# A change to a kernel

A Trainium2 kernel in raw Bass. Each change is traced through the code before it is run; then its result is given, and at the end why.

## The inputs

From the reference program:

~~~python
kernel_name = 'mk_decoder_preln_d2_seqx_r4_310a38'
~~~

The reference program's inputs, by name, type and shape:

~~~text
x: float32 [2, 1024, 256]
ctx_1024: float32 [2, 154, 256]
mask_SxS2_bk0: bool [1024, 154]
L0_attn_norm_g: float32 [256]
L0_attn_norm_b: float32 [256]
L0_attn_qw: float32 [256, 256]
L0_attn_kw: float32 [256, 256]
L0_attn_vw: float32 [256, 256]
L0_attn_ow: float32 [256, 256]
L0_attn_ob: float32 [256]
L0_attn_ffn_norm_g: float32 [256]
L0_attn_ffn_norm_b: float32 [256]
L0_attn_w1: float32 [512, 256]
L0_attn_b1: float32 [512]
L0_attn_w2: float32 [256, 512]
L0_attn_b2: float32 [256]
L0_xattn_w_q: float32 [256, 256]
L0_xattn_w_k: float32 [256, 256]
L0_xattn_w_v: float32 [256, 256]
L0_xattn_w_o: float32 [256, 256]
L0_ffn_rhs: float32 [256, 256]
L1_attn_Wq: float32 [256, 256]
L1_attn_Wk: float32 [256, 256]
L1_attn_Wv: float32 [256, 512]
L1_attn_Wg: float32 [256, 512]
L1_attn_gk_w1: float32 [256, 16]
L1_attn_gk_w2: float32 [16, 256]
L1_attn_gk_b: float32 [256]
L1_attn_Wo: float32 [512, 256]
L1_attn_rms_w: float32 [128]
L1_xattn_wq: float32 [256, 256]
L1_xattn_wk: float32 [256, 256]
L1_xattn_wv: float32 [256, 256]
L1_xattn_wo: float32 [256, 256]
L1_ffn_w1: float32 [1024, 256]
L1_ffn_conv_w: float32 [1024, 1, 3]
L1_ffn_conv_b: float32 [1024]
L1_ffn_w2: float32 [256, 1024]
~~~

## The kernel

This version passes the check below. Parts that the changes do not touch are left out, as marked.

~~~python
from contextlib import ExitStack
import math
import numpy as np
import concourse.bass as bass
from concourse import mybir
F32 = mybir.dt.float32
BF16 = mybir.dt.bfloat16
U8 = mybir.dt.uint8
ALU = mybir.AluOpType
ACT = mybir.ActivationFunctionType
AXX = mybir.AxisListType.X
P = 128
B, T, D = 2, 1024, 256
N = B * T
NT = N // P
BLK = 512
NB = N // BLK
SUB = BLK // P
KD = D // P
H, DH = 16, 16
NP = H // 2
# ... lines 22 to 36 left out
ONE = 1
def gammas():
    g = np.exp(np.linspace(math.log(1 / 32), math.log(1 / 512), H).astype(np.float32)).astype(np.float32)
# ... lines 40 to 92 left out
    def link(self, ins):
        self.n += 1
        ins.then_inc(self.sem, 1)
        self.eng.wait_ge(self.sem, self.off + (self.base + self.n) + ONE)
# ... lines 97 to 113 left out
def tokens(i, s=0, n=1, width=D):
    return bass.ds(i * (SUB * width) + s * width, n * width)
def normalise(nc, R, dve, i, xn, last_sem):
    for s in range(SUB):
        ins = nc.vector.tensor_scalar(
            xn[:, s * D:(s + 1) * D], R.x[:, tokens(i, s)],
            R.mv[:, bass.ds(i * (2 * SUB) + 2 * s, 1)], R.rstd[:, bass.ds(i * SUB + s, 1)],
# ... lines 121 to 130 left out
def block_stats(nc, R, chain, carrier, i):
# ... lines 132 to 139 left out
    chain.link(nc.vector.tensor_scalar(R.mv[:, bass.ds(i * (2 * SUB), 2 * SUB)], R.st_mv[:, :], 1.0, None, ALU.mult))
def rstd_stage(nc, R, name, loaded=False):
    R.sem.next_stage()
    with ExitStack() as ctx:
        var_ready = R.sem(f"{name}_var_ready")
        own = R.sem(f"{name}_own")
        rstd_done = R.sem(f"{name}_rstd_done")
        block = ctx.enter_context(nc.Block())
        @block.vector
        def _(dve):
            if loaded:
                dve.wait_ge(R.s_w, R.all_w)
                dve.wait_ge(R.s_r, R.all_r)
                dve.wait_ge(R.s_c, FIRST_DMAS)
            nc.vector.tensor_scalar(R.rv[:, :], R.mv[:, :].rearrange("p (t c) -> p t c", c=2)[:, :, 1],
                                    EPS, None, ALU.add).then_inc(own, 1)
            dve.wait_ge(own, 1 + ONE)
            nc.vector.reciprocal(R.rv[:, :], R.rv[:, :]).then_inc(var_ready, 1)
        @block.scalar
        def _(act):
            act.wait_ge(var_ready, 1 + ONE)
            nc.scalar.activation(R.rstd[:, :], R.rv[:, :], ACT.Sqrt).then_inc(rstd_done, 1)
def load_stage(nc, R, A):
    R.sem.next_stage()
    with ExitStack() as ctx:
        own = R.sem("load_own")
        shift_rows = ctx.enter_context(nc.sbuf_tensor("shift_rows", [16, 4 * PAIR], F32))
        carrier = R.sem("load_carrier")
        block = ctx.enter_context(nc.Block())
        @block.gpsimd
        def _(pool):
            pool.wait_ge(R.s_c, FIRST_DMAS)
            nc.gpsimd.tensor_copy(R.ident_b[:, :], R.t["ident"][:, :])
            nc.gpsimd.tensor_copy(R.shift_rows[0:16, :], shift_rows[:, :])
        @block.sync
        def _(sp):
            for b in range(B):
                sp.dma_start(R.x[:, b * (NT // B) * D:(b + 1) * (NT // B) * D].rearrange("p (t d) -> p t d", d=D),
                             A["x"][b, :, :].rearrange("(t p) d -> p t d", p=P)).then_inc(R.s_x[b], 16)
# ... lines 179 to 184 stand in the diff
            for b in range(B):
                dve.wait_ge(R.s_x[b], 16)
                with dve.Fori(0, NB // B) as i:
# ... lines 188 to 197 stand in the diff
        def sem(n):
            return (R.sem(f"{name}_{n}"))
        def sb(n, w):
            return ctx.enter_context(nc.sbuf_tensor(f"{name}_{n}", [P, w], F32))
        own, moments_ready, groups_ready, var_ready, rstd_ready = (
            sem(n) for n in ("own", "moments_ready", "groups_ready", "var_ready", "rstd_ready"))
        cmv, gin, gm, tmp, gr = sb("cmv", 8), sb("gin", 8), sb("gm", 8), sb("tmp", 4), sb("gr", 4)
        ps = ctx.enter_context(nc.psum_tensor(f"{name}_ps", [P, 512], F32))
        block = ctx.enter_context(nc.Block())
        v = lambda t: t[:, :].rearrange("p (q c) -> p q c", c=2)
        @block.vector
        def _(dve):
            chain = Chain(dve, own)
            chain.begin(0, 15)
            for q in range(4):
                chain.link(nc.vector.bn_aggr(cmv[:, 2 * q:2 * q + 2], R.cst[:, 12 * q:12 * q + 12]))
            chain.link(nc.vector.tensor_tensor(v(gin)[:, :, 1], v(cmv)[:, :, 0], v(cmv)[:, :, 0], ALU.mult))
            chain.link(nc.vector.tensor_tensor(v(gin)[:, :, 1], v(gin)[:, :, 1], v(cmv)[:, :, 1], ALU.add))
            nc.vector.tensor_copy(v(gin)[:, :, 0], v(cmv)[:, :, 0]).then_inc(moments_ready, 1)
            dve.wait_ge(groups_ready, 1 + ONE)
            chain.link(nc.vector.tensor_copy(gm[:, :], ps[:, 0:8]))
            chain.link(nc.vector.tensor_tensor(tmp[:, :], v(gm)[:, :, 0], v(gm)[:, :, 0], ALU.mult))
            chain.link(nc.vector.tensor_tensor(tmp[:, :], v(gm)[:, :, 1], tmp[:, :], ALU.subtract))
            chain.link(nc.vector.tensor_scalar(tmp[:, :], tmp[:, :], EPS, None, ALU.add))
            nc.vector.reciprocal(tmp[:, :], tmp[:, :]).then_inc(var_ready, 1)
            dve.wait_ge(rstd_ready, 1 + ONE)
            for k in range(KD):
                chain.link(nc.vector.tensor_scalar(gr[:, 2 * k:2 * k + 2], gr[:, 2 * k:2 * k + 2],
                                                   gn[:, k:k + 1], None, ALU.mult))
            chain.link(nc.vector.tensor_tensor(tmp[:, :], v(gm)[:, :, 0], gr[:, :], ALU.mult))
            wide = lambda t: t.unsqueeze(2).to_broadcast([P, 4, 2])
            chain.link(nc.vector.tensor_copy(R.g_scale[:, :].rearrange("p (q c) -> p q c", c=2), wide(gr[:, :])))
            for k in range(KD):
                ins = nc.vector.tensor_scalar(
                    R.g_shift[:, 4 * k:4 * k + 4].rearrange("p (q c) -> p q c", c=2),
                    tmp[:, 2 * k:2 * k + 2].unsqueeze(2).to_broadcast([P, 2, 2]), -1.0, gn[:, 2 + k:3 + k],
                    ALU.mult, ALU.add)
            chain.link(ins)
        @block.tensor
        def _(pe):
            pe.wait_ge(moments_ready, 1 + ONE)
            nc.tensor.matmul(ps[:, 0:8], R.t["group_mean"][:, :], gin[:, :], start=True, stop=True).then_inc(groups_ready, 1)
        @block.scalar
        def _(act):
            act.wait_ge(var_ready, 1 + ONE)
            nc.scalar.activation(gr[:, :], tmp[:, :], ACT.Sqrt).then_inc(rstd_ready, 1)
def to_channels_stage(nc, R, A):
    R.sem.next_stage()
    with ExitStack() as ctx:
        def sem(n):
            return (R.sem(f"ch_{n}"))
        xn_ready, y_saved, turned, xt_saved, own, carrier = (sem(n) for n in ("xn_ready", "y_saved", "turned", "xt_saved", "own", "carrier"))
        xn = ctx.enter_context(nc.sbuf_tensor("ch_xn", [P, SUB * D], F32))
        ps = ctx.enter_context(nc.psum_tensor("ch_ps", [P, 2, 512], F32))
# ... lines 252 to 258 stand in the diff
                dve.wait_ge(turned, i * 2 + ONE)
                dve.wait_ge(y_saved, i + ONE)
                normalise(nc, R, dve, i, xn, xn_ready)
            def channel_stats(i):
                dve.wait_ge(xt_saved, i * 2 + 2 + ONE)
                carried(dve, carrier)
                for k in range(KD):
                    ins = nc.vector.bn_stats(R.cst[:, bass.ds(i * 6 + k * 24, 6)], R.xt[:, bass.ds(i * BLK + k * N, BLK)])
                ins.then_inc(own, 1)
            normal(0)
            with dve.Fori(0, NB - 1) as i:
                normal(i + 1)
                channel_stats(i)
            channel_stats(NB - 1)
        @block.gpsimd
        def _(pool):
            pool.wait_ge(R.s_c, FIRST_DMAS)
            with pool.Fori(0, NB) as i:
                pool.wait_ge(xn_ready, i + 1 + ONE)
                nc.gpsimd.tensor_tensor(
                    R.y[:, tokens(i, 0, SUB)].rearrange("p (s d) -> p s d", d=D),
                    xn[:, :].rearrange("p (s d) -> p s d", d=D),
                    R.t["ob"][:, :].unsqueeze(1).to_broadcast([P, SUB, D]), ALU.add).then_inc(y_saved, 1)
        @block.tensor
        def _(pe):
            pe.wait_ge(R.s_c, FIRST_DMAS)
            with pe.Fori(0, NB) as i:
                pe.wait_ge(xn_ready, i + 1 + ONE)
                for k in range(KD):
                    pe.wait_ge(xt_saved, i * 2 + ONE)
                    for s in range(SUB):
                        ins = nc.tensor.transpose(ps[:, k, s * P:(s + 1) * P], xn[:, s * D + k * P:s * D + (k + 1) * P], R.t["ident"][:, :])
                    ins.then_inc(turned, 1)
        @block.scalar
        def _(act):
            with act.Fori(0, NB) as i:
                for k in range(KD):
                    act.wait_ge(turned, i * 2 + k + 1 + ONE)
                    nc.scalar.activation(R.xt[:, bass.ds(i * BLK + k * N, BLK)], ps[:, k, :], ACT.Copy).then_inc(xt_saved, 1)
RET_HEAD = "X J R K0".split()
RET_CHUNKS = "S0 O0 K1 A0 S1 Y0 O1 K2 T0 A1 S2 Y1 O2 K3 T1 A2 S3 Y2 O3 T2 A3".split()
RET_TURN = "X J Y3 T3 R K0 B".split()
RET_TAIL = "Y3 T3 B".split()
def retention_stage(nc, R):
    R.sem.next_stage()
    with ExitStack() as ctx:
        def sem(n):
            return (R.sem(f"ret_{n}"))
        def sb(n, w):
            return ctx.enter_context(nc.sbuf_tensor(f"ret_{n}", [P, w], F32))
        (xg_ready, q_ready, qk_ready, q_saved, k_saved, qd_ready, qn_ready, qroot_ready, kv_ready, ktok_saved, kroot_ready, v_ready,
         s_ready, a_ready, o_ready, o_saved, su_ready, state_ready, y_ready, y_made, yt_ready, yt_saved, y_kept, upd_own, own, rk_own, rq_own, carrier) = (
            sem(n) for n in "xg_ready q_ready qk_ready q_saved k_saved qd_ready qn_ready qroot_ready kv_ready ktok_saved kroot_ready v_ready "
            "s_ready a_ready o_ready o_saved su_ready state_ready y_ready y_made yt_ready yt_saved y_kept upd_own own rk_own rq_own carrier".split())
# ... lines 313 to 326 left out
        def schedule(eng):
            for st in RET_HEAD:
                yield st[0], 0, 0, 0
            with eng.Fori(0, NB - 1) as i:
                for st in RET_CHUNKS + RET_TURN:
                    s = int(st[1:] or 0)
                    ii = i + 1 if st in ("X", "J", "R", "K0") else i
                    yield st[0], s, ii, ii * SUB + s
            for st in RET_CHUNKS + RET_TAIL:
                s = int(st[1:] or 0)
                yield st[0], s, NB - 1, (NB - 1) * SUB + s
        @block.vector
        def _(dve):
            dve.wait_ge(R.s_r, R.all_r)
# ... lines 341 to 343 left out
            for st, s, i, c in schedule(dve):
                b = s % 2
                if st == "X":
                    dve.wait_ge(kv_ready, i * SUB + ONE)
                    for k in range(KD):
                        ins = nc.vector.tensor_scalar(
                            xg[:, k * BLK:(k + 1) * BLK], R.xt[:, bass.ds(i * BLK + k * N, BLK)],
                            R.g_scale[:, bass.ds(i + k * 4, 1)], R.g_shift[:, bass.ds(i + k * 4, 1)], ALU.mult, ALU.add)
                    ins.then_inc(xg_ready, 1)
                    dve.wait_ge(state_ready, i * (SUB + 1) + ONE)
                    nc.vector.tensor_scalar(state[:, :], state[:, :], W["keep"][:, bass.ds(i, 1)], None, ALU.mult).then_inc(state_ready, 1)
# ... lines 355 to 360 left out
                elif st == "R":
# ... lines 362 to 365 left out
                    nc.vector.reciprocal(rq[:, :], rq[:, :]).then_inc(rq_own, 1)
                elif st == "K":
# ... lines 368 to 371 left out
                    nc.vector.reciprocal(rk[:, :], rk[:, :]).then_inc(rk_own, 1)
# ... lines 373 to 404 left out
                elif st == "B":
                    dve.wait_ge(yt_saved, i * SUB + SUB + ONE)
                    carried(dve, carrier)
                    for k in range(KD):
                        ins = nc.vector.bn_stats(R.cst[:, bass.ds(i * 6 + k * 24, 6)], R.xt[:, bass.ds(i * BLK + k * N, BLK)])
                    ins.then_inc(own, 1)
        @block.gpsimd
        def _(pool):
            pool.wait_ge(R.s_r, R.all_r)
# ... lines 414 to 426 left out
        def _(pe):
            pe.wait_ge(R.s_r, R.all_r)
            for st, s, i, c in schedule(pe):
                b = s % 2
                if st == "J":
                    pe.wait_ge(xg_ready, i + 1 + ONE)
# ... lines 433 to 480 left out
                elif st == "A":
# ... lines 482 to 496 left out
                    pe.wait_ge(yt_saved, c + ONE)
                    for kk in range(KD):
                        ins = nc.tensor.matmul(ps[:, Y, 0:D], ot[:, kk * P:(kk + 1) * P], W["ow"][:, kk * D:(kk + 1) * D],
                                               start=(kk == 0), stop=(kk == KD - 1))
                    ins.then_inc(y_ready, 1)
                elif st == "T":
                    pe.wait_ge(y_made, c + 1 + ONE)
                    for k in range(KD):
                        ins = nc.tensor.transpose(ps[:, Y, k * P:(k + 1) * P], ynew[:, k * P:(k + 1) * P], W["ident"][:, :])
                    ins.then_inc(yt_ready, 1)
        @block.scalar
        def _(act):
            for st, s, i, c in schedule(act):
                if st == "J":
                    act.wait_ge(s_ready, i * SUB + ONE)
                    act.wait_ge(qd_ready, i + ONE)
                    act.wait_ge(q_ready, i + 1 + ONE)
                    nc.scalar.activation(qt[:, :].rearrange("p (k n) -> p k n", k=KD), ps[:, 0:2, :], ACT.Copy)
                    nc.scalar.activation(qsq[:, :].rearrange("p (k n) -> p k n", k=KD), ps[:, 0:2, :], ACT.Square).then_inc(q_saved, 1)
                elif st == "R":
                    act.wait_ge(qn_ready, i + 1 + ONE)
                    act.wait_ge(rq_own, 2 * i + ONE)
                    nc.scalar.activation(qroot[:, :], ps[:, Y, 0:SUB], ACT.Sqrt).then_inc(qroot_ready, 1)
                elif st == "K":
                    act.wait_ge(kv_ready, c + 1 + ONE)
                    act.wait_ge(su_ready, c + ONE)
                    act.wait_ge(v_ready, c + ONE)
                    nc.scalar.activation(ktok[:, :], ps[:, KV, 0:D], ACT.Copy)
                    nc.scalar.activation(ksq[:, :], ps[:, KV, 0:D], ACT.Square, accum_out=kn2[:, 0:1]).then_inc(ktok_saved, 1)
                    act.wait_ge(ktok_saved, c + 1 + ONE)
                    nc.scalar.activation(kroot[:, :], kn2[:, :], ACT.Sqrt).then_inc(kroot_ready, 1)
                elif st == "A":
                    act.wait_ge(o_ready, c + 1 + ONE)
                    act.wait_ge(y_ready, c + ONE)
                    nc.scalar.activation(ot[:, :], ps[:, O, 0:D], ACT.Copy).then_inc(o_saved, 1)
                elif st == "T":
                    act.wait_ge(yt_ready, c + 1 + ONE)
# ... lines 534 to 540 stand in the diff
        def sem(n):
            return (R.sem(f"ffn_{n}"))
        def sb(n, w):
            return ctx.enter_context(nc.sbuf_tensor(f"ffn_{n}", [P, w], F32))
        xg_ready, h_ready, act_ready, out_ready, xy_added, x_done, own, carrier = (
            sem(n) for n in "xg_ready h_ready act_ready out_ready xy_added x_done own carrier".split())
        HB = BLK // 2
        xg, hs = ([sb(f"{n}{h}", w) for h in range(2)] for n, w in (("xg", KD * HB), ("hs", 4 * HB)))
        ps = ctx.enter_context(nc.psum_tensor("ffn_ps", [P, 8, 512], F32))
        OUT = 4
        W = R.t
# ... lines 552 to 561 stand in the diff
        @block.vector
# ... lines 563 to 576 stand in the diff
                    if h == 1:
                        dve.wait_ge(x_done, i * 2 + 2 + ONE)
                        chain.begin(i, 3)
                        block_stats(nc, R, chain, carrier, i)
        @block.gpsimd
        def _(pool):
            with pool.Fori(0, NB) as i:
                pool.wait_ge(xg_ready, i * 2 + 1 + ONE)
                nc.gpsimd.tensor_tensor(R.x[:, tokens(i, 0, SUB)], R.x[:, tokens(i, 0, SUB)], R.y[:, tokens(i, 0, SUB)],
                                        ALU.add).then_inc(xy_added, 1)
        @block.tensor
        def _(pe):
            for st, h, i, n in schedule(pe):
                if st == "H":
                    pe.wait_ge(xg_ready, n + 1 + ONE)
                    for m in range(4):
                        if m == 0:
                            pe.wait_ge(act_ready, before(n) + ONE)
                        for k in range(KD):
# ... lines 596 to 602 stand in the diff
                        for m in range(4):
                            ins = nc.tensor.matmul(ps[:, OUT + h, s * D:(s + 1) * D], hs[h][:, m * HB + s * P:m * HB + (s + 1) * P],
                                                   W["w2"][:, m * D:(m + 1) * D], start=(m == 0), stop=(m == 3))
                    ins.then_inc(out_ready, 1)
        @block.scalar
        def _(act):
            for st, h, i, n in schedule(act):
                if st == "H":
                    act.wait_ge(h_ready, n + 1 + ONE)
                    act.wait_ge(out_ready, before(n) + ONE)
                    for m in range(4):
                        ins = nc.scalar.activation(hs[h][:, m * HB:(m + 1) * HB], ps[:, 2 * h + m // 2, (m % 2) * HB:(m % 2 + 1) * HB],
                                                   ACT.Silu, bias=W["b1"][:, m:m + 1])
                    ins.then_inc(act_ready, 1)
ROW0 = (0, MT[0], MT[0] + MT[1])
PROLOGUE = "X Q M0 M1 M2 M3 M4 M5 M6 M7 P".split()
UNITS = ("T0 T1 Q N0 T2 N1 M0 T3 N2 M1 T4 N3 M2 T5 M3 O W0 T6 M4 T7 M5 T8 M6 T9 M7 W1 T10 T11 F P W2".split(),
         "X T0 T1 N0 T2 N1 Q T3 N2 M0 T4 N3 M1 T5 M2 W0 T6 M3 T7 M4 T8 M5 T9 M6 W1 T10 M7 T11 F P W2".split())
EPILOGUE = "N0 N1 N2 N3 O".split()
def xattn_stage(nc, R, layer):
    zero_mask = layer == 0
    L = f"xa{layer}_"
    R.sem.next_stage()
    with ExitStack() as ctx:
        def sem(n):
            return (R.sem(L + n))
        def sb(n, w, dt=F32):
            return ctx.enter_context(nc.sbuf_tensor(L + n, [P, w], dt))
        (xn_ready, turned, xt_saved, c_copied, q_ready, q_saved, k_ready, k_saved, v_ready, v_saved,
         sc_ready, sc_copied, zero_found, sc_made, max_made, parts_ready, mt_ready, mt_saved, s_ready, nz_ready, t_ready,
         e_ready, w_ready, od_ready, o_saved, out_ready, x_done, mask_ready, mask_own, parts_own, o_own, tail_own,
         carrier, pool_carrier) = (
            sem(n) for n in "xn_ready turned xt_saved c_copied q_ready q_saved k_ready k_saved v_ready v_saved "
            "sc_ready sc_copied zero_found sc_made max_made parts_ready mt_ready mt_saved s_ready nz_ready t_ready "
            "e_ready w_ready od_ready o_saved out_ready x_done mask_ready mask_own parts_own o_own tail_own "
            "carrier pool_carrier".split())
        xn, xt, cs = sb("xn", SUB * D), sb("xt", KD * BLK), sb("cs", KD * PAIR)
# ... lines 640 to 657 left out
        def schedule(eng):
            def unit(i, kk, first=False, last=False):
                for st in UNITS[kk]:
                    letter, n = st[0], int(st[1:] or 0)
                    if letter in "XQMP":
                        ii, half = i + kk, 1 - kk
                        if last:
                            continue
                    elif letter in "NO":
                        ii, half = i - 1 + kk, 1 - kk
                        if first:
                            continue
                    else:
                        ii, half = i, kk
                    yield letter, n, ii, half, ii * 2 + half
            for st in PROLOGUE:
                yield st[0], int(st[1:] or 0), 0, 0, 0
            yield from unit(0, 0, first=True)
            with eng.Fori(0, NB - 1) as i:
                yield from unit(i, 1)
                yield from unit(i + 1, 0)
            yield from unit(NB - 1, 1, last=True)
            for st in EPILOGUE:
                yield st[0], int(st[1:] or 0), NB - 1, 1, NB * 2 - 1
        @block.vector
        def _(dve):
# ... lines 684 to 693 left out
            for st, n, i, kk, u in schedule(dve):
# ... lines 695 to 747 left out
                elif st == "N":
# ... lines 749 to 757 left out
                    quotients.link(nc.vector.reciprocal(rd[:, c], src))
                    nc.vector.tensor_tensor(ot[:, kk * BLK + n * P:kk * BLK + (n + 1) * P], ps[:, OD, c], rd[:, c], ALU.mult).then_inc(o_saved, 1)
                elif st == "O":
# ... lines 761 to 765 left out
                    dve.sem_inc(x_done, 1)
                    block_stats(nc, R, tail, carrier, i)
        @block.gpsimd
        def _(pool):
            for st, n, i, kk, u in schedule(pool):
                if st == "X":
                    pool.wait_ge(v_ready, i * 2 + ONE)
                    nc.gpsimd.tensor_copy(cs[:, :], W["ctx"][:, bass.ds(i * (KD * PAIR), KD * PAIR)]).then_inc(c_copied, 1)
                    if not zero_mask:
                        pool.wait_ge(mask_ready, i + ONE)
                        nc.gpsimd.tensor_copy(mf[:, :], W["mask"][:, bass.ds(i * (SUB * CTX), SUB * CTX)]).then_inc(mask_own, 1)
# ... lines 777 to 780 left out
                        nc.gpsimd.tensor_copy(
                            mb[:, bass.ds(i * (SUB * PAIR), SUB * PAIR)].rearrange("p (s a k) -> p s a k", s=SUB, a=2),
# ... lines 783 to 787 left out
        def _(pe):
            for st, n, i, kk, u in schedule(pe):
# ... lines 790 to 819 left out
                elif st == "M":
# ... lines 821 to 828 left out
                    for g in range(2):
                        ins = nc.tensor.matmul(ps[:, 5 + g, 0:PAIR], qt[kk][:, s * P:(s + 1) * P], kb[kk][:, (pr + g) * PAIR:(pr + g + 1) * PAIR],
                                               start=True, stop=zero_mask)
                        if not zero_mask:
                            ins = nc.tensor.matmul(ps[:, 5 + g, 0:PAIR], R.ident_b[:, :], mb[:, bass.ds(i * (SUB * PAIR) + s * PAIR, PAIR)],
# ... lines 834 to 840 left out
                elif st == "T":
# ... lines 842 to 849 left out
                    else:
                        for s in range(SUB):
                            nc.tensor.matmul(ps[0:MT[j], n % 3, s * P:(s + 1) * P],
                                             mb[:, bass.ds(i * (SUB * PAIR) + s * PAIR + ROW0[j], MT[j])], R.ident_b[:, :],
# ... lines 854 to 857 left out
                elif st == "W":
                    pe.wait_ge(weights_ready, u * 12 + 4 * n + 4 + ONE)
                    if n == 0:
                        pe.wait_ge(o_saved, u * 4 + ONE)
                        if kk == 0:
                            pe.wait_ge(x_done, i + ONE)
# ... lines 864 to 904 left out
def int8_stage(nc, R):
    R.sem.next_stage()
    with ExitStack() as ctx:
        def sem(n):
            return (R.sem(f"i8_{n}"))
        def sb(n, w, dt=F32):
            return ctx.enter_context(nc.sbuf_tensor(f"i8_{n}", [P, w], dt))
        (rs_ready, rs_row_ready, wq_ready, xq_ready, turned, xt_saved, out_ready, x_done, own, round_own, tail_own, carrier) = (
            sem(n) for n in "rs_ready rs_row_ready wq_ready xq_ready turned xt_saved out_ready x_done own round_own tail_own carrier".split())
        wmax, wrow, wf, wq = sb("wmax", KD), sb("wrow", D), sb("wf", KD * D), sb("wq", KD * D, BF16)
        winv = sb("winv", D)
        xn, am, ri, ls = sb("xn", SUB * D), sb("am", SUB), sb("ri", SUB), sb("ls", NT)
        xq, xt, sc = sb("xq", SUB * D, BF16), sb("xt", KD * BLK, BF16), sb("sc", SUB * D)
        ps = ctx.enter_context(nc.psum_tensor("i8_ps", [P, 8, 512], F32))
        W = R.t
        block = ctx.enter_context(nc.Block())
        xtp = [ps[:, k, 0:256].bitcast(BF16) for k in range(KD)]
        @block.vector
        def _(dve):
            chain = Chain(dve, own)
            chain.begin(0, 9)
            chain.link(nc.vector.tensor_reduce(wmax[:, :], W["rhs_t"][:, :].rearrange("p (k n) -> p k n", k=KD), AXX, ALU.max,
                                               apply_absolute_value=True))
            chain.link(nc.vector.tensor_scalar(wmax[:, :], wmax[:, :], 1e-12, 1.0 / 127.0, ALU.max, ALU.mult))
            dve.sem_inc(rs_ready, 1)
            dve.wait_ge(rs_row_ready, 1 + ONE)
            chain.link(nc.vector.tensor_copy(wrow[:, :], ps[:, 2, 0:D]))
            chain.link(nc.vector.reciprocal(winv[:, :], wrow[:, :]))
            chain.link(nc.vector.tensor_tensor(wf[:, :].rearrange("p (k n) -> p k n", k=KD), W["rhs"][:, :].rearrange("p (k n) -> p k n", k=KD),
                                               winv[:, :].unsqueeze(1).to_broadcast([P, KD, D]), ALU.mult))
            chain.link(nc.vector.tensor_scalar(wf[:, :], wf[:, :], MAGIC, MAGIC, ALU.add, ALU.subtract))
            chain.link(nc.vector.tensor_scalar(wf[:, :], wf[:, :], 127.0, -127.0, ALU.min, ALU.max))
            chain.link(nc.vector.tensor_copy(wq[:, :], wf[:, :]))
            dve.sem_inc(wq_ready, 1)
            chain.link(nc.vector.memset(am[:, :], 0.0))
            chain.end()
            rounding, tail = Chain(dve, round_own), Chain(dve, tail_own)
            def rounded(i):
                rounding.begin(i, 5)
                dve.wait_ge(xq_ready, i + ONE)
                for s in range(SUB):
                    ins = nc.vector.tensor_scalar(
                        xn[:, s * D:(s + 1) * D], R.x[:, tokens(i, s)],
                        R.mv[:, bass.ds(i * (2 * SUB) + 2 * s, 1)], R.rstd[:, bass.ds(i * SUB + s, 1)], ALU.subtract, ALU.mult)
# ... lines 949 to 956 stand in the diff
                rounding.link(ins)
                nc.vector.tensor_scalar(xq[:, :], xn[:, :], -MAGIC, None, ALU.add).then_inc(xq_ready, 1)
            def scaled(i):
                tail.begin(i, 5)
                dve.wait_ge(out_ready, i + 1 + ONE)
                for s in range(SUB):
                    ins = nc.vector.scalar_tensor_tensor(sc[:, s * D:(s + 1) * D], ps[:, 4 + s, 0:D], ls[:, bass.ds(i * SUB + s, 1)],
                                                         wrow[:, :], ALU.mult, ALU.mult)
                tail.link(ins)
                dve.sem_inc(x_done, 1)
                tail.link(nc.vector.tensor_tensor(R.x[:, tokens(i, 0, SUB)], sc[:, :], R.x[:, tokens(i, 0, SUB)], ALU.add))
                block_stats(nc, R, tail, carrier, i)
            rounded(0)
            with dve.Fori(0, NB - 1) as i:
                rounded(i + 1)
                scaled(i)
            scaled(NB - 1)
        @block.tensor
        def _(pe):
            pe.wait_ge(rs_ready, 1 + ONE)
            for k in range(KD):
                ins = nc.tensor.matmul(ps[:, 2, k * P:(k + 1) * P], wmax[:, k:k + 1].to_broadcast([P, P]), W["ident"][:, :], start=True, stop=True)
            ins.then_inc(rs_row_ready, 1)
            def turns(i):
                pe.wait_ge(xq_ready, i + 1 + ONE)
                pe.wait_ge(xt_saved, i + ONE)
                for k in range(KD):
                    for s in range(SUB):
                        ins = nc.tensor.transpose(xtp[k][:, s * P:(s + 1) * P], xq[:, s * D + k * P:s * D + (k + 1) * P], R.ident_b[:, :])
                ins.then_inc(turned, 1)
            def products(i):
                pe.wait_ge(xt_saved, i + 1 + ONE)
                pe.wait_ge(x_done, i + ONE)
                for s in range(SUB):
                    for k in range(KD):
                        ins = nc.tensor.matmul(ps[:, 4 + s, 0:D], xt[:, k * BLK + s * P:k * BLK + (s + 1) * P], wq[:, k * D:(k + 1) * D],
                                               start=(k == 0), stop=(k == KD - 1))
# ... lines 994 to 1006 left out
GLA_HEAD = "X 1 Q L K g N G P0 P1".split()
GLA_CHUNKS = "M0 P2 M1 P3 M2 M3".split()
GLA_TURN = "X 1 Q L K g N G t0 P0 w0 t1 P1 w1 S".split()
GLA_TAIL = "N t0 w0 t1 w1 S".split()
def gla_stage(nc, R):
    R.sem.next_stage()
    with ExitStack() as ctx:
        def sem(n):
            return (R.sem(f"gla_{n}"))
        def sb(n, w, dt=F32):
            return ctx.enter_context(nc.sbuf_tensor(f"gla_{n}", [P, w], dt))
        (xn_ready, turned, xt_saved, q_mm, q_saved, k_mm, k_saved, g1_mm, g1_saved, gl_mm, z_ready, zneg_ready,
         e_ready, l_ready, g_ready, gate_mm, gate_e, gate_ready, sums_mm, c_ready, eq_ready, q1_ready, kt_mm,
         es_ready, kd_ready, v_mm, v_saved, scores_mm, a_ready, sst_ready, su_mm, state_done, o_mm, og_ready, sq_ready,
         log_ready, rr_ready, on_ready, ot_mm, ot_saved, out_mm, x_done, own, carrier) = (
# ... lines 1022 to 1024 left out
            "log_ready rr_ready on_ready ot_mm ot_saved out_mm x_done own carrier".split())
# ... lines 1026 to 1035 left out
        def schedule(eng):
            for st in GLA_HEAD:
                s = int(st[1:] or 0)
                yield st[0], s, 0, s
            with eng.Fori(0, NB - 1) as i:
                for st in GLA_CHUNKS + GLA_TURN:
                    s = int(st[1:] or 0)
                    ii = i + 1 if st[0] in "X1QLKgNG" or st in ("P0", "P1") else i
                    yield st[0], s, ii, ii * SUB + s
            i = NB - 1
            for st in GLA_CHUNKS + GLA_TAIL:
                s = int(st[1:] or 0)
                yield st[0], s, i + (st == "N"), i * SUB + s
# ... lines 1049 to 1053 left out
        def _(dve):
# ... lines 1055 to 1060 left out
            for st, s, i, c in schedule(dve):
# ... lines 1062 to 1093 left out
                elif st == "M":
                    dve.wait_ge(state_done, c + i + ONE)
                    if s == 0:
                        nc.vector.tensor_scalar(state[:, :], state[:, :], W["keep"][:, bass.ds(i, 1)], None, ALU.mult).then_inc(state_done, 1)
# ... lines 1098 to 1124 left out
                elif st == "w":
                    dve.wait_ge(out_mm, i * 2 + s + 1 + ONE)
                    nc.vector.tensor_tensor(R.x[:, tokens(i, 2 * s, 2)], ps[:, 3, :], R.x[:, tokens(i, 2 * s, 2)], ALU.add).then_inc(x_done, 1)
                elif st == "S":
                    dve.wait_ge(x_done, i * 2 + 2 + ONE)
# ... lines 1130 to 1138 left out
        def _(pe):
            def project(bank, w, xs, signal):
# ... lines 1141 to 1144 left out
                ins.then_inc(signal, 1)
            for st, s, i, c in schedule(pe):
# ... lines 1147 to 1231 left out
                elif st == "w":
                    pe.wait_ge(ot_saved, i * 2 + s + 1 + ONE)
                    pe.wait_ge(x_done, i * 2 + s + ONE)
# ... lines 1235 to 1240 left out
        def _(act):
            for st, s, i, c in schedule(act):
# ... lines 1243 to 1272 left out
                elif st == "G":
# ... lines 1274 to 1308 left out
BN_STEPS = "h0 h1 H0 h2 H1 h3 H2 h4 H3 h5 H4 h6 H5 h7 H6 H7 R0 R1 Q0 R2 Q1 V0 R3 Q2 V1 Q3 V2 V3".split()
def bitnet_stage(nc, R):
    R.sem.next_stage()
    with ExitStack() as ctx:
        def sem(n):
            return (R.sem(f"bn_{n}"))
        def sb(n, w, dt=F32):
            return ctx.enter_context(nc.sbuf_tensor(f"bn_{n}", [P, w], dt))
        (sums_own, sums_ready, mean_ready, inv_ready, xn_own, xq_ready, turned, xt_saved, sr_ready, own, h_mm, hs_ready, t0_ready,
         tap_ready, conv_ready, f_ready, tr_mm, r_own, r_ready, q_ready, qt_mm, qt_saved, out_mm, x_done) = (
            sem(n) for n in "sums_own sums_ready mean_ready inv_ready xn_own xq_ready turned xt_saved sr_ready own h_mm hs_ready t0_ready "
            "tap_ready conv_ready f_ready tr_mm r_own r_ready q_ready qt_mm qt_saved out_mm x_done".split())
# ... lines 1321 to 1326 left out
        with ExitStack() as ctx1:
            def sb1(n, w, dt=F32):
                return ctx1.enter_context(nc.sbuf_tensor(f"bn_{n}", [P, w], dt))
            junk = sb1("junk", KD * FH)
            xn, xq, am, sc, ri = sb1("xn", SUB * D), sb1("xq", SUB * D, BF16), sb1("am", SUB), sb1("sc", SUB), sb1("ri", SUB)
# ... lines 1332 to 1338 left out
            with nc.Block() as block:
                @block.vector
                def _(dve):
                    chain = Chain(dve, xn_own)
                    with dve.Fori(0, NB) as i:
                        chain.begin(i, 5)
                        dve.wait_ge(xq_ready, i + ONE)
                        for s in range(SUB):
                            ins = nc.vector.tensor_scalar(
                                xn[:, s * D:(s + 1) * D], R.x[:, tokens(i, s)],
                                R.mv[:, bass.ds(i * (2 * SUB) + 2 * s, 1)], R.rstd[:, bass.ds(i * SUB + s, 1)], ALU.subtract, ALU.mult)
                        chain.link(ins)
                        chain.link(nc.vector.tensor_reduce(am[:, :], xn[:, :].rearrange("p (s d) -> p s d", d=D), AXX, ALU.max,
# ... lines 1352 to 1354 left out
                        chain.link(nc.vector.tensor_scalar(sc[:, :], am[:, :], 1e-5, 1.0 / 127.0, ALU.max, ALU.mult))
                        chain.link(nc.vector.reciprocal(ri[:, :], sc[:, :]))
                        for s in range(SUB):
                            ins = nc.vector.tensor_scalar(xn[:, s * D:(s + 1) * D], xn[:, s * D:(s + 1) * D], ri[:, s:s + 1], MAGIC, ALU.mult, ALU.add)
# ... lines 1359 to 1367 left out
                    nc.vector.reciprocal(winv[:, :], wm[:, :]).then_inc(inv_ready, 1)
# ... lines 1369 to 1388 left out
                def _(act):
# ... lines 1390 to 1392 left out
                    with act.Fori(0, NB) as i:
                        act.wait_ge(turned, i + 1 + ONE)
                        for k in range(KD):
                            nc.scalar.activation(xq_t[:, bass.ds(i * BLK + k * HX + 1, BLK)], ps[:, k, 0:256].bitcast(BF16), ACT.Copy)
                        act.wait_ge(sr_ready, i + 1 + ONE)
                        nc.scalar.activation(srow[:, bass.ds(i * BLK + 1, BLK)], ps[:, 2, :], ACT.Copy).then_inc(xt_saved, 1)
# ... lines 1399 to 1403 left out
        with nc.Block() as block:
            def schedule(eng):
                with eng.Fori(0, NB) as i:
                    for st in BN_STEPS:
                        n, per = int(st[1]), NC if st[0] in "hH" else SUB
                        yield st[0], n, i, i * per + n, i * per + max(n - 1, 0)
            @block.vector
            def _(dve):
                for st, c, i, n, used in schedule(dve):
                    b = c % 2
                    if st == "h":
                        dve.wait_ge(h_mm, n + 1 + ONE)
                        dve.wait_ge(conv_ready, used + ONE)
                        nc.vector.tensor_tensor(hs[b][:, 1:BLK + 1], ps[:, b, :], srow[:, bass.ds(i * BLK + 1, BLK)], ALU.mult)
                        for e in range(2):
                            ins = nc.vector.scalar_tensor_tensor(
                                hs[b][:, e * (BLK + 1):e * (BLK + 1) + 1], ps[:, HALO + b, e:e + 1], W["halo_keep"][:, bass.ds(i * 2 + e, 1)],
                                srow[:, bass.ds(i * BLK + e * (BLK + 1), 1)], ALU.mult, ALU.mult)
                        ins.then_inc(hs_ready, 1)
                    elif st == "H":
# ... lines 1424 to 1432 left out
                    elif st == "R":
# ... lines 1434 to 1437 left out
                        dve.wait_ge(x_done, i * SUB + ONE)
# ... lines 1439 to 1441 left out
                        nc.vector.reciprocal(ri2[:, c:c + 1], sc2[:, c:c + 1]).then_inc(r_own, 1)
# ... lines 1443 to 1450 left out
                    elif st == "V":
                        dve.wait_ge(out_mm, n + 1 + ONE)
                        nc.vector.scalar_tensor_tensor(R.x[:, tokens(i, c)], ps[:, OUT, 0:D], os[:, c:c + 1], R.x[:, tokens(i, c)],
                                                       ALU.mult, ALU.add).then_inc(x_done, 1)
            @block.tensor
            def _(pe):
                for st, c, i, n, used in schedule(pe):
                    b = c % 2
                    if st == "h":
# ... lines 1460 to 1462 left out
                        for k in range(KD):
                            nc.tensor.matmul(ps[:, b, :], w1q[:, k * FH + c * P:k * FH + (c + 1) * P], xq_t[:, bass.ds(i * BLK + k * HX + 1, BLK)],
                                             start=(k == 0), stop=(k == KD - 1))
                        for e in range(2):
                            for k in range(KD):
                                ins = nc.tensor.matmul(ps[:, HALO + b, e:e + 1], w1q[:, k * FH + c * P:k * FH + (c + 1) * P],
                                                       xq_t[:, bass.ds(i * BLK + k * HX + e * (BLK + 1), 1)], start=(k == 0), stop=(k == KD - 1))
# ... lines 1470 to 1485 left out
                    elif st == "V":
                        pe.wait_ge(qt_saved, n + 1 + ONE)
                        pe.wait_ge(x_done, n + ONE)
# ... lines 1489 to 1492 left out
            def _(act):
                for st, c, i, n, used in schedule(act):
# ... lines 1495 to 1497 left out
                        act.wait_ge(conv_ready, used + ONE)
                        nc.scalar.activation(t0[b][:, :], hs[b][:, 0:BLK], ACT.Identity, scale=W["conv_w"][:, 3 * c:3 * c + 1],
                                             bias=W["conv_b"][:, c:c + 1]).then_inc(t0_ready, 1)
                    elif st == "H":
                        act.wait_ge(conv_ready, n + 1 + ONE)
                        nc.scalar.activation(f[:, c * BLK:(c + 1) * BLK], f[:, c * BLK:(c + 1) * BLK], ACT.Silu).then_inc(f_ready, 1)
                    elif st == "Q":
                        act.wait_ge(qt_mm, n + 1 + ONE)
                        act.wait_ge(out_mm, used + ONE)
                        nc.scalar.activation(hqt[b][:, :], ps[:, QT, :].bitcast(BF16), ACT.Copy).then_inc(qt_saved, 1)
def store_stage(nc, R, out):
    R.sem.next_stage()
    with ExitStack() as ctx:
        stored = R.sem("stored")
        block = ctx.enter_context(nc.Block())
        @block.sync
        def _(sp):
            sp.dma_start(out.rearrange("b (t p) d -> p (b t) d", p=P),
                         R.x[:, :].rearrange("p (t d) -> p t d", d=D)).then_inc(stored, 16)
            sp.wait_ge(stored, 16 + ONE)
def program(nc, A, out, stages=99, only=None):
    R = Space()
    with ExitStack() as ctx:
        def sb(n, w, dt=F32):
            return ctx.enter_context(nc.sbuf_tensor(n, [P, w], dt))
        R.x, R.mv, R.rv, R.rstd = sb("x_res", NT * D), sb("mv", 2 * NT), sb("rv", NT), sb("rstd", NT)
        R.st, R.st_mv = sb("st", 6 * SUB), sb("st_mv", 2 * SUB)
        R.order = [n for n in A if n not in ("x", "shift_rows")]
        R.t = {n: sb(f"w_{n}", A[n].shape[1], A[n].dtype) for n in R.order}
        R.eps = R.t["eps"]
        R.ident_b, R.shift_rows = sb("ident_b", P, BF16), sb("shift_rows_b", 4 * PAIR, BF16)
        R.sem = Semaphores(nc)
        R.s_x = [ctx.enter_context(nc.semaphore(f"x{b}_loaded")) for b in range(B)]
        R.s_c, R.s_r, R.s_w = (ctx.enter_context(nc.semaphore(n)) for n in ("first_loaded", "layer0_loaded", "weights_loaded"))
        R.second = [n for n in R.order if n in SECOND]
        R.third = [n for n in R.order if n not in FIRST and n not in SECOND]
        R.all_r, R.all_w = 16 * len(R.second), 16 * len(R.third)
# ... lines 1535 to 1541 stand in the diff
            with ExitStack() as ctx2:
                def sb2(n, w, dt=F32):
                    return ctx2.enter_context(nc.sbuf_tensor(n, [P, w], dt))
                R.y, R.xt, R.cst = sb2("y_res", NT * D), sb2("xt", KD * N), sb2("cst", 48)
                R.g_scale, R.g_shift = sb2("g_scale", 8), sb2("g_shift", 8)
                to_channels_stage(nc, R, A)
                affine_stage(nc, R, "gn1", R.t["gn1"])
                retention_stage(nc, R)
                affine_stage(nc, R, "gn2", R.t["gn2"])
                ffn_stage(nc, R)
        later = (lambda: xattn_stage(nc, R, 0), lambda: int8_stage(nc, R), lambda: gla_stage(nc, R),
                 lambda: xattn_stage(nc, R, 1), lambda: bitnet_stage(nc, R))
        for n, stage in enumerate(later, 1):
            if wanted(n):
                if n != only:
                    rstd_stage(nc, R, f"ln{n}", n == 1)
                stage()
        store_stage(nc, R, out)
def rows(w):
    k = max(w.shape[0] // P, 1)
    return np.ascontiguousarray(w.reshape(k, -1, w.shape[1]).transpose(1, 0, 2).reshape(-1, k * w.shape[1]))
def cols(v):
    return np.ascontiguousarray(v.reshape(-1, P).T)
def bcast(v):
    return np.ascontiguousarray(np.broadcast_to(v[None, :], (P, v.shape[0])))
def layout(inp):
    n = {k: np.asarray(v) for k, v in inp.items()}
    f32 = constants()
    a = {"x": n["x"]}
    a["ident"], a["group_mean"] = f32.pop("ident"), f32.pop("group_mean")
    a["ob"] = bcast(n["L0_attn_ob"])
    a["gn1"] = np.concatenate([cols(n["L0_attn_norm_g"]), cols(n["L0_attn_norm_b"])], 1)
    a["gn2"] = np.concatenate([cols(n["L0_attn_ffn_norm_g"]), cols(n["L0_attn_ffn_norm_b"])], 1)
    a["qw"], a["kw"] = rows(n["L0_attn_qw"].T), rows(n["L0_attn_kw"].T)
    a["kvw"] = rows(np.concatenate([n["L0_attn_kw"].T, n["L0_attn_vw"].T], 1))
    a["ow"] = rows(n["L0_attn_ow"].T)
    a["b2"] = bcast(n["L0_attn_b2"])
    a["w1"], a["b1"], a["w2"] = rows(n["L0_attn_w1"].T), cols(n["L0_attn_b1"]), rows(n["L0_attn_w2"].T)
# ... lines 1580 to 1599 left out
def kernel(**inputs):
# ... lines 1601 to 1604 left out
    aps = {n: nc.dram_tensor(f"in_{n}", a.shape, mybir.dt.from_np(a.dtype), kind="ExternalInput").ap() for n, a in arrays.items()}
# ... lines 1606 to 1609 left out
~~~

## The check

Each version is built for the chip and then run in the instruction-level simulator with its race detector on. The run must end, and the outputs must be finite and agree with the reference within bounds. A version can fail by a data race, a semaphore race, a deadlock, NaN or inf, wrong values, a read of memory that it has not written, or a refusal by the build. The simulator fills memory that was never written with NaN and refuses most reads of bytes that still belong to an earlier tile.

## Change 1, to the kernel above

~~~diff
--- before.py
+++ after.py
@@ -179,6 +179,7 @@
             sp.dma_start(shift_rows[:, :], A["shift_rows"]).then_inc(R.s_c, 16)
             for n in FIRST[1:]:
                 sp.dma_start(R.t[n][:, :], A[n]).then_inc(R.s_c, 16)
+            load_named(R, A, sp, R.second, R.s_r)
         @block.vector
         def _(dve):
             chain = Chain(dve, own)
@@ -188,10 +189,9 @@
                     chain.begin(i, 3)
                     block_stats(nc, R, chain, carrier, i + b * (NB // B))
                     chain.end(NB // B)
-def load_rest(nc, R, A, sp):
-    for names, signal in ((R.second, R.s_r), (R.third, R.s_w)):
-        for n in names:
-            sp.dma_start(R.t[n][0:A[n].shape[0], :], A[n]).then_inc(signal, 16)
+def load_named(R, A, sp, names, signal):
+    for n in names:
+        sp.dma_start(R.t[n][0:A[n].shape[0], :], A[n]).then_inc(signal, 16)
 def affine_stage(nc, R, name, gn):
     R.sem.next_stage()
     with ExitStack() as ctx:
@@ -252,7 +252,7 @@
         block = ctx.enter_context(nc.Block())
         @block.sync
         def _(sp):
-            load_rest(nc, R, A, sp)
+            load_named(R, A, sp, R.third, R.s_w)
         @block.vector
         def _(dve):
             def normal(i):
@@ -534,7 +534,7 @@
                     for k in range(KD):
                         ins = nc.scalar.activation(R.xt[:, bass.ds(i * BLK + k * N + s * P, P)], ps[:, Y, k * P:(k + 1) * P], ACT.Copy)
                     ins.then_inc(yt_saved, 1)
-FFN_STEPS = "H1 V0 H0 V1".split()
+FFN_STEPS = "H1 G0 V0 H0 G1 V1".split()
 def ffn_stage(nc, R):
     R.sem.next_stage()
     with ExitStack() as ctx:
@@ -552,10 +552,11 @@
         block = ctx.enter_context(nc.Block())
         before = lambda n: max(n - 1, 0) if isinstance(n, int) else n - 1
         def schedule(eng):
-            yield "H", 0, 0, 0
+            for st in ("G0", "H0", "G1"):
+                yield st[0], int(st[1]), 0, int(st[1])
             with eng.Fori(0, NB - 1) as i:
                 for st in FFN_STEPS:
-                    h, ii = int(st[1]), i + 1 if st == "H0" else i
+                    h, ii = int(st[1]), i + 1 if st in ("G0", "H0", "G1") else i
                     yield st[0], h, ii, ii * 2 + h
             for st in ("H1", "V0", "V1"):
                 yield st[0], int(st[1]), NB - 1, (NB - 1) * 2 + int(st[1])
@@ -563,14 +564,14 @@
         def _(dve):
             chain = Chain(dve, own)
             for st, h, i, n in schedule(dve):
-                if st == "H":
+                if st == "G":
                     dve.wait_ge(h_ready, before(n) + ONE)
                     for k in range(KD):
                         ins = nc.vector.tensor_scalar(
                             xg[h][:, k * HB:(k + 1) * HB], R.xt[:, bass.ds(i * BLK + k * N + h * HB, HB)],
                             R.g_scale[:, bass.ds(i + k * 4, 1)], R.g_shift[:, bass.ds(i + k * 4, 1)], ALU.mult, ALU.add)
                     ins.then_inc(xg_ready, 1)
-                else:
+                elif st == "V":
                     dve.wait_ge(out_ready, n + 1 + ONE)
                     dve.wait_ge(xy_added, i + 1 + ONE)
                     nc.vector.tensor_tensor(R.x[:, tokens(i, 2 * h, 2)], ps[:, OUT + h, :], R.x[:, tokens(i, 2 * h, 2)], ALU.add).then_inc(x_done, 1)
@@ -596,7 +597,7 @@
                             ins = nc.tensor.matmul(ps[:, 2 * h + m // 2, (m % 2) * HB:(m % 2 + 1) * HB], W["w1"][:, k * F1 + m * P:k * F1 + (m + 1) * P],
                                                    xg[h][:, k * HB:(k + 1) * HB], start=(k == 0), stop=(k == KD - 1))
                     ins.then_inc(h_ready, 1)
-                else:
+                elif st == "V":
                     pe.wait_ge(act_ready, n + 1 + ONE)
                     pe.wait_ge(x_done, before(n) + ONE)
                     for s in range(2):
@@ -949,8 +950,9 @@
                 rounding.link(ins)
                 rounding.link(nc.vector.tensor_reduce(am[:, :], xn[:, :].rearrange("p (s d) -> p s d", d=D), AXX, ALU.max,
                                                       apply_absolute_value=True))
-                rounding.link(nc.vector.tensor_scalar(ls[:, bass.ds(i * SUB, SUB)], am[:, :], 1e-12, 1.0 / 127.0, ALU.max, ALU.mult))
-                rounding.link(nc.vector.reciprocal(ri[:, :], ls[:, bass.ds(i * SUB, SUB)]))
+                nc.vector.tensor_scalar(ls[:, bass.ds(i * SUB, SUB)], am[:, :], 1e-12, 1.0 / 127.0, ALU.max, ALU.mult)
+                rounding.link(nc.vector.tensor_scalar(ri[:, :], am[:, :], 1e-12, 1.0 / 127.0, ALU.max, ALU.mult))
+                rounding.link(nc.vector.reciprocal(ri[:, :], ri[:, :]))
                 dve.wait_ge(turned, i + ONE)
                 for s in range(SUB):
                     ins = nc.vector.tensor_scalar(xn[:, s * D:(s + 1) * D], xn[:, s * D:(s + 1) * D], ri[:, s:s + 1], MAGIC, ALU.mult, ALU.add)
@@ -1535,7 +1537,7 @@
         load_stage(nc, R, A)
         alone = only is not None and only > 0
         if alone:
-            load_rest(nc, R, A, nc.sync)
+            load_named(R, A, nc.sync, R.third, R.s_w)
         rstd_stage(nc, R, "ln0", alone)
         wanted = lambda n: n == only if only is not None else n < stages
         if wanted(0):
~~~

### Trace

1. Hunks in order.
 - `load_stage`, SP: adds `load_named(R, A, sp, R.second, R.s_r)`, which writes the second group of `R.t` and increments `s_r`.
 - `load_rest` is replaced by `load_named`, with names and signal as arguments.
 - `to_channels_stage`, SP: loads only `R.third` on `s_w`.
 - `FFN_STEPS` and the ffn `schedule`: new letter `G`, with `G0`, `H0`, `G1` as prologue.
 - ffn vector: the `xg` fill moves from `H` to `G`; the `else` becomes `elif st == "V"`.
 - ffn tensor: `else` becomes `elif st == "V"`.
 - int8 `rounded`: `ls` is written without a link, `ri` is computed from `am`, and the reciprocal runs in place.
 - `program`: the `alone` path loads only `R.third`.

2. New names. `load_named(R, A, sp, names, signal)` has five parameters and all three calls pass five. It is a module function, so its position after `load_stage` does not matter. `R.second`, `R.third`, `R.s_r` and `R.s_w` are printed in `program` above the changed region that holds `load_stage(nc, R, A)`, so they exist at the call. No printed call to `load_rest` is left.

3. Moved loads: can anything touch the second group's bytes while those DMAs are in flight? The tensors `R.t` are allocated in the outermost `ExitStack`, before the load stage, and stay allocated to the end. The load stage's temporary `shift_rows` is therefore a different allocation. Is the read ordered? Retention opens with `dve.wait_ge(R.s_r, R.all_r)`, and pool and PE have the same line. `R.all_r` is `16 * len(R.second)`, and each name is loaded once, in the load stage. The total is needed, so no partial completion of several DMAs on one semaphore can pass the wait; the Trainium skill's DMA page warns that only the full count means all data landed.
 `s_r` does not come from `R.sem`, so `next_stage` does not name it, and `s_w` already crosses stages likewise. Members of FIRST and SECOND are in left-out lines. An earlier load cannot remove an order that the `s_r` waits gave, and the third group is still issued where it was, counted by `all_w` in the `ln1` wait.
 In the `alone` path `load_stage` supplies `s_r` and `program` supplies `s_w`; `rstd_stage(..., alone)` waits on both. Each name is loaded exactly once on either path.

4. FFN sequence by hand, with `NB` = 2048/512 = 4. Letters with n:
 - prologue: G 0, H 0, G 1.
 - i=0: H 1, G 2, V 0, H 2, G 3, V 1.
 - i=1: H 3, G 4, V 2, H 4, G 5, V 3.
 - i=2: H 5, G 6, V 4, H 6, G 7, V 5.
 - tail: H 7, V 6, V 7.
 G, H and V each run n = 0..7 once and in order. `ii` for `G1` is i+1, so the largest block index is 3, and `i + k * 4` reaches 7 in the 8 columns of `g_scale`. The last `xt` column read is k=1, i=3, h=1: 1536+2048+256+256 = 4096, the buffer's width.

5. Does G overwrite an `xg` half that PE still reads? G n writes `xg[n % 2]`, last read by H n-2. The line is `dve.wait_ge(h_ready, before(n) + ONE)`: G 2 needs one H finished, which is H 0; G 3 needs two, so H 1; G 7 needs six, so H 5. `ins.then_inc(h_ready, 1)` sits on the last matmul of each H, and matmuls complete in program order by the TensorE page. G 0 and G 1 need zero and write buffers never read in this stage. The WAR holds at every trip.

6. Does H read filled data? `pe.wait_ge(xg_ready, n + 1 + ONE)`: H 1 needs two increments, G 0 and G 1; H 7 needs eight. Only G increments `xg_ready`, on its second tensor_scalar, on one FIFO engine. A count cannot be met by a different fill.

7. Could the new order close a cycle? The DVE queue is G0 G1 | G2 V0 G3 V1 | G4 V2 G5 V3 | G6 V4 G7 V5 | V6 V7. The PE queue is H0 | H1 V0 H2 V1 | H3 V2 H4 V3 | and so on.
 Trip 0: H0 needs G0. G1 needs nothing. H1 needs G1. G2 needs H0. PE V0 needs ACT H0 (`act_ready` 1). DVE V0 needs PE V0 and `xy_added` 1, for which pool needs only `xg_ready` 1. H2 needs G2 and `act_ready` 1. G3 needs H1, which is ahead of V0 on PE. PE V1 needs ACT H1 and `x_done` 0. DVE V1 follows.
 Middle trip: H3 needs G3, queued before DVE V1, and `act_ready` 2; PE V2 needs `x_done` 1. G4 needs H2, which precedes.
 ACT H 2 needs `out_ready` 1, given by PE V0 ahead of H2.
 Tail: H7 needs G7, which needs H5; V6 and V7 follow. Every wait points backwards, so there is no cycle.

8. Other ffn engines. Pool's `xg_ready` 2i+1 is met earlier or at the same place; it writes `R.x` block i while DVE may be on an earlier block, and DVE adds to block i only after `xy_added` i+1. Disjoint tokens leave no race. The scalar loop handles only `H`, and PE ignores `G`. The `if h == 1` tail with `block_stats` is inside the V branch, run four times, so `chain.begin(i, 3)` keeps its count. G uses no PSUM; banks 0-3 and 4-5 keep their waits on `act_ready`, `h_ready`, `out_ready` and `x_done`.

9. int8: link count. `rounding.begin(i, 5)`: normalise, reduce, `ri` scale, reciprocal, multiply-add give five links. The count agrees.

10. int8: the unlinked `ls` write. It reads `am` after the reduce's link. Its reader is `scaled(i)`, through `ls[:, bass.ds(i * SUB + s, 1)]`. The Trainium skill's VectorE page warns that a same-engine read after write can be stale without a wait, so is there one? The next instruction, the `ri` scale, increments `round_own`, and the link waits for it. The queue is strict FIFO, so that completion stands behind the `ls` write; two further links and the whole of `rounded(i+1)` come before `scaled(i)`. For i=3, `rounded(3)`'s links and `scaled(2)` come between.
 `am` is rewritten by the next reduce, after later links. `ri` was last read by the previous round's four tensor_scalars, whose last is linked. The in-place reciprocal follows the `ri` link.

11. Values: `ri` gets max(am, 1e-12)/127, the same number as `ls`, then its reciprocal; `ls` keeps the scale for `scaled`. Both writes are fp32 SBUF operands of SUB columns, legal for VectorE.

12. Weighing. No fault follows from the printed lines. The riskiest access is G 2i+3 rewriting `xg[1]` a half-block ahead, closed by `dve.wait_ge(h_ready, before(n) + ONE)`; next is the unlinked `ls`, closed by the link on the `ri` scale. The forecast is a pass, with the left-out Chain and Semaphores bodies as the remaining doubt.

Verdict before the run: it passes the check (chance of passing: 93 in 100).

### Result

The version failed with a semaphore race.

~~~text
SemaphoreRace: DVE (I-9470) waits for semaphore $158 ffn_xy_added >= 2, which can be met by SP (I-2027) (incremented it to 1), Pool (I-2198) (incremented it to 2) and also by Pool (I-2198) (incremented it to 2), Pool (I-2198) (incremented it to 3): on hardware the wait may pass after either.
~~~

## Trying a fix

DVE's V 0 waits for `xy_added` >= i+1+ONE = 2, meant to count SP's increment and Pool's block 0 add. Pool's block 1 add can supply the second count instead if SP's is late. Pool waits only for `xg_ready` 2i+1+ONE; for i=1 that needs G 2. Before, the fill of G 2 followed V 0 on DVE, so the second add came after V 0's wait. `FFN_STEPS` with "G0 V0" and the early `G1` put it ahead. Likely nothing else orders Pool after SP's increment. A repair must put Pool's add i after DVE's `xy_added` waits for block i-1 while keeping the early fills. Pool waiting for `x_done` 2i+ONE does this without touching the schedule.

~~~diff
--- before.py
+++ after.py
@@ -584,4 +584,5 @@
             with pool.Fori(0, NB) as i:
                 pool.wait_ge(xg_ready, i * 2 + 1 + ONE)
+                pool.wait_ge(x_done, i * 2 + ONE)
                 nc.gpsimd.tensor_tensor(R.x[:, tokens(i, 0, SUB)], R.x[:, tokens(i, 0, SUB)], R.y[:, tokens(i, 0, SUB)],
                                         ALU.add).then_inc(xy_added, 1)
~~~

Pool's add i now follows V 2i-1, so both waits on `xy_added` for block i-1 are behind it. The new wait is itself safe: V 2i increments `x_done` only after Pool's add i. No cycle arises, since V 2i-1 needs only Pool's add i-1 and the fills ahead of it need no later add. The remaining risk is a second race between the early G increments and waits on `xg_ready` or `h_ready`, resting on the left-out Semaphores body. Chance of passing: 88 in 100.

The patched version passed the check.

The run confirms that the added `x_done` wait cures the race with the early fills kept; the patched version was not run on a chip. "must put Pool's add i after DVE's `xy_added` waits for block i-1" asks too much: before the change, fill 2i followed only V 2i-2, one of the two waits. The patch gives up the overlap of add i with V 2i-1. That nothing else ordered Pool's second add after SP's increment is not a guess: the message gives a set that meets the wait without SP's increment. The early `G1` did not help to cause the race: fill 1 stood ahead of V 0 before the change too, and "G0 V0" alone moved fill 2 ahead of it.

## Why change 1 failed

The rule, from how the checker counts: an increment that a wait did not count is safe when it is ordered after the wait, or after all the increments that the wait counted. Before the change, the fill in H2 stood behind V0 on the vector queue. Pool's second add therefore followed a wait that had already counted both SP's increment and the first add, and this also covered V1's wait.

On a chip the values look safe (not run): either set contains Pool's first add, the Trainium skill's GPSIMD page says an instruction completes when all eight cores have finished, and the second trip touches block 1 tokens only. Only the checker objects.

The trace in hindsight. Step 8 went wrong: "Pool's `xg_ready` 2i+1 is met earlier or at the same place" noted the exact change and then tested only `R.x` bytes. It assumed that earlier increments of `xy_added` are harmless. Step 4's own list, "G 2, V 0", was enough to show that the fill which releases Pool's second trip now stands ahead of V0.

Step 7's queues are right, but they settle deadlock only. Step 6's "A count cannot be met by a different fill" was asserted too quickly: G0 and G1 both run without any data wait, so H0's `xg_ready` wait needed the same test. What probably covers it is `dve.wait_ge(h_ready, before(n) + ONE)`, which holds DVE until SP has incremented `h_ready`; that SP raises `xg_ready` earlier is unseen. The same step's "Only G increments `xg_ready`" also leaves out SP's own increment, which the `ONE` in the wait stands for.

Step 12's "No fault follows from the printed lines" therefore did not hold, and it named the `xg[1]` bytes as the riskiest place when it was the `xy_added` count.

To carry over. When a producer is moved ahead of a consumer on one queue, check every third engine that waits on that producer's semaphore: recompute whether its next increment can now come before the wait meant for its previous one, even where the data are disjoint. If it can, it is still safe when it is ordered after all the increments that the wait counts, SP's among them; it races only when it has neither order.
